# A change to a kernel

A Trainium2 kernel in Tile for eight cores. Each change is traced through the code before it is run; then its result is given, and at the end why.

## The inputs

From the reference program:

~~~python
kernel_name = 'mk_sandwich_d1_jaxref_r4_7fc7d1'
_drawn_inputs = setup_float32
def setup_float32(seed: int=0):
    np.random.seed(seed)
    _w = jnp.asarray
    def _L0_attn_setup():
        import jax, jax.numpy as jnp
        import numpy as np
        B, S, D = (2, 512, 256)
        H = 16
        HD = D // H
        SCALE = HD ** (-0.5)
        key = jax.random.key(0)
        ks = jax.random.split(key, 9)
        init = lambda k, shape: jax.random.normal(k, shape, dtype=jnp.float32) * (1.0 / np.sqrt(shape[-1]))
        return {'x': jax.random.normal(ks[0], (B, S, D), dtype=jnp.float32), 'wq': init(ks[1], (D, D)), 'bq': jnp.zeros((D,), jnp.float32), 'wk': init(ks[2], (D, D)), 'bk': jnp.zeros((D,), jnp.float32), 'wv': init(ks[3], (D, D)), 'bv': jnp.zeros((D,), jnp.float32), 'wo': init(ks[4], (D, D)), 'bo': jnp.zeros((D,), jnp.float32)}
    _L0_attn_in = _L0_attn_setup()
    def _L0_ffn_setup():
        import jax, jax.numpy as jnp
        import numpy as np
        TOP_K = 2
        key = jax.random.key(0)
        ks = jax.random.split(key, 6)
        B, S, D, E = (8, 1024, 256, 8)
        s = 1.0 / np.sqrt(D)
        return {'x': jax.random.normal(ks[0], (B, S, D), dtype=jnp.float32), 'Wr': jax.random.normal(ks[1], (D, E), dtype=jnp.float32) * s, 'br': jnp.zeros((E,), dtype=jnp.float32), 'W1': jax.random.normal(ks[2], (E, D, D), dtype=jnp.float32) * s, 'b1': jnp.zeros((E, D), dtype=jnp.float32), 'W2': jax.random.normal(ks[3], (E, D, D), dtype=jnp.float32) * s, 'b2': jnp.zeros((E, D), dtype=jnp.float32)}
    _L0_ffn_in = _L0_ffn_setup()
    _d = {'L0_attn_x': _L0_attn_in['x'], 'L0_attn_wq': _L0_attn_in['wq'], 'L0_attn_bq': _L0_attn_in['bq'], 'L0_attn_wk': _L0_attn_in['wk'], 'L0_attn_bk': _L0_attn_in['bk'], 'L0_attn_wv': _L0_attn_in['wv'], 'L0_attn_bv': _L0_attn_in['bv'], 'L0_attn_wo': _L0_attn_in['wo'], 'L0_attn_bo': _L0_attn_in['bo'], 'L0_ffn_Wr': _L0_ffn_in['Wr'], 'L0_ffn_br': _L0_ffn_in['br'], 'L0_ffn_W1': _L0_ffn_in['W1'], 'L0_ffn_b1': _L0_ffn_in['b1'], 'L0_ffn_W2': _L0_ffn_in['W2'], 'L0_ffn_b2': _L0_ffn_in['b2']}
    _x0 = _d['L0_attn_x']
    _d['L0_attn_x'] = jax.random.normal(jax.random.fold_in(jax.random.key(0), 1), (4, 2048, 256), dtype=_x0.dtype)
    del _x0
    return _d
def setup_float32(seed=0):
    import zlib
    import numpy as np
    out = dict(_drawn_inputs(seed))
    spreads = {'L0_attn_bq': (0.0, 0.1),
     'L0_attn_bk': (0.0, 0.1),
     'L0_attn_bv': (0.0, 0.1),
     'L0_attn_bo': (0.0, 0.1),
     'L0_ffn_br': (0.0, 0.1),
     'L0_ffn_b1': (0.0, 0.1),
     'L0_ffn_b2': (0.0, 0.1)}
    factors = {}
    for name, (base, spread) in spreads.items():
        noise = np.random.default_rng([zlib.crc32(name.encode()), seed]).standard_normal(out[name].shape)
        drawn = base * np.exp(spread * noise) if base else spread * noise
        out[name] = jnp.asarray(drawn.astype(out[name].dtype))
    for name, factor in factors.items():
        out[name] = (out[name] * factor).astype(out[name].dtype)
    return out
def setup_inputs():
    return {k: jnp.asarray(v).astype(jnp.bfloat16) for k, v in setup_float32(0).items()}
~~~

## The kernel

This version passes the check below.

~~~python
import contextlib
from collections import deque
import ml_dtypes
import numpy as np
import concourse.bass as bass
import concourse.tile as tile
from concourse import mybir
from concourse.masks import make_identity
BF = mybir.dt.bfloat16
F32 = mybir.dt.float32
U32 = mybir.dt.uint32
I32 = mybir.dt.int32
ACTF = mybir.ActivationFunctionType
ALU = mybir.AluOpType
AX = mybir.AxisListType
PSUM = bass.MemoryType.PSUM
ENG = mybir.EngineType
D = 256
H = 16
NU = 8
EPS = 1e-5
SBANKS = 3
SEGMENTS = [[0], [1, 2, 3, 4], [5, 6, 7]]
PHASES = [[0, 1, 2, 3, 4, 5], [6], [7]]
SENDS = [[0, 1, 2, 3, 4, 5], [6], [7]]
BIG = 3.0e38
SAFE = 280.0
def input_shard_spec():
    return {"L0_attn_x": (("core_a", "core_b"), None, None)}
def score_tiles():
    tiles, rot = [], 0
    for seg in SEGMENTS:
        streams = []
        for r in range(4):
            pieces = []
            for u in seg:
                for g in range(4):
                    pieces.append((u, 2 * u, 4 * g + r, 128, 0))
                for g in range(4):
                    pieces.append((u, 2 * u + 1, 4 * g + r, 64, 64))
                for j in range(2 * u):
                    for g in range(4):
                        pieces.append((u, j, 4 * g + r, 128, 0))
            banks, cur, used = [], [], 0
            for pc in pieces:
                if used + pc[3] > 512:
                    banks.append(cur)
                    cur, used = [], 0
                cur.append((used, pc))
                used += pc[3]
            banks.append(cur)
            streams.append(banks)
        order = []
        for i in range(max(len(s) for s in streams)):
            for r in range(4):
                if i < len(streams[r]):
                    order.append((r, streams[r][i]))
        tiles += [order[i : i + SBANKS] for i in range(0, len(order), SBANKS)]
    return tiles
def kernel(tc, ins, outs):
    nc = tc.nc
    out = outs[0]
    xs = ins["L0_attn_x"][0]
    with contextlib.ExitStack() as st:
        const = st.enter_context(tc.tile_pool(name="const", bufs=1))
        work = st.enter_context(tc.tile_pool(name="work", bufs=3))
        small = st.enter_context(tc.tile_pool(name="small", bufs=10))
        tmp = st.enter_context(tc.tile_pool(name="tmp", bufs=1))
        sqp = st.enter_context(tc.tile_pool(name="sqp", bufs=3))
        ppool = st.enter_context(tc.tile_pool(name="ppool", bufs=8))
        ps_s = st.enter_context(tc.tile_pool(name="ps_s", bufs=2, space=PSUM))
        ps_o = st.enter_context(tc.tile_pool(name="ps_o", bufs=1, space=PSUM))
        ps_m = st.enter_context(tc.tile_pool(name="ps_m", bufs=1, space=PSUM))
        st.enter_context(tc.manual_schedule(engines={ENG.PE, ENG.Activation, ENG.DVE, ENG.Pool}))
        xw = [const.tile([128, 2, D], BF, name=f"xw{i}") for i in range(8)]
        def load_x(i):
            src = xs[256 * i : 256 * i + 256, :]
            nc.sync.dma_start(out=xw[i][:], in_=src.rearrange("(j q) d -> q j d", q=128))
        wraw = {nm: const.tile([128, 2, D], BF, name=nm) for nm in ("wq", "wk", "wv", "wo")}
        def load_w(eng, nm):
            eng.dma_start(out=wraw[nm][:], in_=ins[f"L0_attn_{nm}"].rearrange("(k p) n -> p k n", p=128))
        braw = const.tile([1, 2, D], BF, name="braw")
        bv_bc = const.tile([128, D], BF, name="bv_bc")
        bo_bc = const.tile([128, D], BF, name="bo_bc")
        xown = const.tile([128, NU, D], BF, name="xown")
        x0c = const.tile([128, 2], BF, name="x0c")
        wr_b = const.tile([128, 2, 8], BF, name="wr_b")
        br_b = const.tile([1, 8], BF, name="br_b")
        maskc = const.tile([128, 64], BF, name="maskc")
        load_x(0)
        load_w(nc.sync, "wk")
        nc.gpsimd.dma_start(out=braw[:, 0, :], in_=ins["L0_attn_bq"][None, :])
        nc.gpsimd.dma_start(out=braw[:, 1, :], in_=ins["L0_attn_bk"][None, :])
        load_x(1)
        load_w(nc.sync, "wq")
        load_w(nc.sync, "wv")
        nc.sync.dma_start(out=bv_bc[:], in_=ins["L0_attn_bv"][None, :].to_broadcast([128, D]))
        k_ = np.arange(128)[:, None]
        q_ = np.arange(64)[None, :]
        mtab = np.stack([np.where(k_ <= q_, BIG, 0.0), np.where(k_ - 64 <= q_, BIG, 0.0)])
        mtab = nc.inline_tensor(mtab.astype(ml_dtypes.bfloat16), name="mtab")
        c_ = np.arange(256)[None, :]
        ftab = np.stack([np.where(c_ <= 128 * (k_ // 64) + 64 * p + k_ % 64, 0.0, -BIG) for p in range(2)])
        ftab = nc.inline_tensor(ftab.astype(ml_dtypes.bfloat16), name="ftab")
        fmask = const.tile([128, 256], BF, name="fmask")
        p_pe = nc.tensor.partition_id() % 2
        p_sp = nc.sync.partition_id() % 2
        nc.sync.dma_start(out=maskc[:], in_=mtab[bass.ds(p_sp, 1), :, :].rearrange("a p o -> p (a o)"))
        for i in range(2, 8):
            load_x(i)
        for v in range(2):
            src = xs.rearrange("(u s) d -> s u d", s=256)[bass.ds(p_sp * 64 + 128 * v, 64), :, :]
            nc.sync.dma_start(out=xown[64 * v : 64 * v + 64, :, :], in_=src)
        nc.sync.dma_start(out=fmask[:], in_=ftab[bass.ds(p_sp, 1), :, :].rearrange("a p o -> p (a o)"))
        load_w(nc.sync, "wo")
        nc.sync.dma_start(out=bo_bc[:], in_=ins["L0_attn_bo"][None, :].to_broadcast([128, D]))
        nc.sync.dma_start(
            out=x0c[:],
            in_=xs[0:1, :].rearrange("a (k p) -> p (a k)", p=128),
            allow_slow_non_contiguous=True,
        )
        nc.sync.dma_start(out=wr_b[:], in_=ins["L0_ffn_Wr"].rearrange("(k p) n -> p k n", p=128))
        nc.sync.dma_start(out=br_b[:], in_=ins["L0_ffn_br"][None, :])
        one1 = const.tile([1, 1], F32, name="one1")
        nc.vector.memset(one1[:], 1.0)
        actw = const.tile([1, 1], F32, name="actw")
        nc.scalar.activation(actw[:], one1[:], ACTF.Exp)
        zer = const.tile([128, 512], BF, name="zer")
        nc.vector.memset(zer[:], 0.0)
        wpad = {nm: const.tile([128, 2, 4, 4, 32], BF, name=nm + "p") for nm in ("wk", "wq")}
        nc.vector.memset(wpad["wk"][:], 0.0)
        nc.vector.memset(wpad["wq"][:], 0.0)
        ones16 = const.tile([H, 1], F32, name="ones16")
        nc.gpsimd.memset(ones16[:], 1.0)
        brow = const.tile([1, 2, 4, 4, 32], BF, name="brow")
        nc.gpsimd.memset(brow[:], 0.0)
        nc.gpsimd.memset(brow[:, 1, :, :, 16:17], 1.0)
        ones128 = const.tile([1, 128], BF, name="ones128")
        nc.gpsimd.memset(ones128[:], 1.0)
        onesq = const.tile([128, 128], F32, name="onesq")
        mhalf = const.tile([128, 8], F32, name="mhalf")
        nc.gpsimd.memset(mhalf[:], -0.5)
        one1b = const.tile([1, 1], BF, name="one1b")
        nc.gpsimd.memset(one1b[:], 1.0)
        ident = const.tile([128, 128], BF, name="ident")
        make_identity(nc, ident[:])
        nc.gpsimd.memset(onesq[:], 1.0)
        idle = ps_s.tile([128, SBANKS, 512], F32, name="s_ps", tag="s")
        def dummy(n):
            for i in range(n):
                nc.tensor.matmul(idle[:, 0, :], lhsT=zer[:, 0:128], rhs=zer[:], start=True, stop=True)
        dummy(8)
        for i, nm in ((1, "wk"), (0, "wq")):
            for kd in range(2):
                nc.scalar.copy(
                    wpad[nm][:, kd, :, :, 0:16],
                    wraw[nm][:, kd, :].rearrange("p (g h e) -> p g h e", g=4, h=4),
                )
            nc.scalar.copy(
                brow[:, i, :, :, 0:16], braw[:, i, :].rearrange("o (g h e) -> o g h e", g=4, h=4)
            )
        bqk = const.tile([128, 2, 4], F32, name="bqk")
        def bias_cols():
            bps = ps_o.tile([128, 8], F32, name="bps", tag="o")
            for i in range(2):
                for g in range(4):
                    nc.tensor.matmul(
                        bps[:, i * 4 + g : i * 4 + g + 1],
                        lhsT=brow[:, i, g, :, :].rearrange("o h e -> o (h e)"),
                        rhs=one1b[:],
                        start=True,
                        stop=True,
                    )
            nc.vector.tensor_copy(bqk[:].rearrange("p a g -> p (a g)"), bps[:])
        at_end = [None]
        def rstd_of(mv, n, eps=EPS):
            P = mv.shape[0]
            ve = small.tile([P, n], F32, name="ve", tag=f"ve{P}_{n}")
            rs = small.tile([P, n], F32, name="rs", tag=f"rs{P}_{n}")
            (nc.vector if at_end[0] is not None else nc.gpsimd).tensor_scalar(ve[:], mv[:, :, 1], eps, None, ALU.add)
            nc.gpsimd.tensor_tensor(rs[:], ve[:], mhalf[0:P, 0:n], ALU.pow)
            return rs
        def stats(src_list):
            P = src_list[0].shape[0]
            n = len(src_list)
            mv = small.tile([P, n, 2], F32, name="mv", tag=f"mv{P}_{n}")
            for i, s in enumerate(src_list):
                bs = small.tile([P, 6], F32, name="bs", tag=f"bs{P}")
                nc.vector.bn_stats(bs[:], s)
                nc.vector.bn_aggr(mv[:, i, :], bs[:])
            return mv
        startup = [True, 0]
        def misc(shape, dt, name):
            startup[1] ^= 1
            if startup[0] and not startup[1]:
                return ps_o.tile(shape, dt, name=name, tag="o")
            return ps_m.tile(shape, dt, name=name, tag="m")
        KT = [[const.tile([128, 2, 256], BF, name=f"KT{i}_{a}") for a in range(2)] for i in range(8)]
        QT = [const.tile([128, 4, 128], BF, name=f"QT{i}") for i in range(8)]
        VA = [const.tile([128, 2, H, 32], BF, name=f"VA{i}") for i in range(8)]
        norms = const.tile([128, 8, 3, 4, 4], F32, name="norms")
        sel = const.tile([128, 4], BF, name="sel")
        nc.vector.memset(sel[:], 0.0)
        for r in range(4):
            nc.vector.memset(sel[32 * r : 32 * r + 16, r : r + 1], 1.0)
        def project(i):
            mv = stats([xw[i][:, 0, :], xw[i][:, 1, :]])
            rs = rstd_of(mv, 2)
            yield 2, 0
            xn = work.tile([128, 2, D], BF, name="xn")
            for t in range(2):
                nc.vector.tensor_scalar(
                    xn[:, t, :], xw[i][:, t, :], mv[:, t, 0:1], rs[:, t : t + 1], ALU.subtract, ALU.mult
                )
            nc.gpsimd.memset(VA[i][:, :, :, 16:32], 1.0)
            yield 1, 1.0
            if i == 0:
                tp = ps_s.tile([128, 2, 256], BF, name="tp0", tag="s")[:]
            else:
                bank = misc([128, 512], F32, "tp")
                tp = bank[:, 0:256].bitcast(BF).rearrange("p (k t) -> p k t", k=2)
                copy_out = add_norms(bank[:, 256:512])
            for kd in range(2):
                for t in range(2):
                    nc.tensor.transpose(
                        tp[:, kd, t * 128 : t * 128 + 128], xn[:, t, kd * 128 : kd * 128 + 128], ident[:]
                    )
            xT = work.tile([128, 2, 256], BF, name="xT")
            nc.vector.tensor_copy(xT[:], tp)
            if i > 0:
                copy_out()
            own = xT[:].rearrange("p k (t v q) -> p k t v q", t=2, v=2)
            yield 1, 1.1
            def k_mm(kp, g):
                for kd in range(2):
                    nc.tensor.matmul(
                        kp,
                        lhsT=wpad["wk"][:, kd, g, :, :].rearrange("p h e -> p (h e)"),
                        rhs=xT[:, kd, :],
                        start=kd == 0,
                        stop=kd == 1,
                    )
            def q_mm(qp):
                for g in range(4):
                    for kd in range(2):
                        nc.tensor.matmul(
                            qp[:, g, :].rearrange("p (t q) -> p t q", t=2),
                            lhsT=wpad["wq"][:, kd, g, :, :].rearrange("p h e -> p (h e)"),
                            rhs=own[:, kd, :, bass.ds(p_pe, 1), :].rearrange("p t a q -> p t (a q)"),
                            start=kd == 0,
                            stop=kd == 1,
                        )
            def k_evac(kp, gp):
                nc.vector.tensor_tensor(
                    KT[i][gp][:],
                    kp,
                    bqk[:, 1, 2 * gp : 2 * gp + 2].unsqueeze(2).to_broadcast([128, 2, 256]),
                    ALU.add,
                )
            def q_evac(qp):
                nc.vector.tensor_tensor(
                    QT[i][:], qp, bqk[:, 0, :].unsqueeze(2).to_broadcast([128, 4, 128]), ALU.add
                )
            if i == 0:
                s1 = ps_s.tile([128, SBANKS, 512], F32, name="s_ps", tag="s")
                kp = s1[:, 0, :].rearrange("p (b t) -> p b t", b=2)
                k_mm(kp[:, 0, :], 2)
                k_mm(kp[:, 1, :], 3)
                k_evac(kp, 1)
                qp = ps_o.tile([128, 4, 128], F32, name="qp", tag="o")
                q_mm(qp)
                q_evac(qp)
                s2 = ps_s.tile([128, SBANKS, 512], F32, name="s_ps", tag="s")
                for g in range(2):
                    k_mm(s2[:, g, 0:256], g)
                for g in range(2):
                    nc.scalar.activation(
                        KT[i][0][:, g, :],
                        s2[:, g, 0:256],
                        ACTF.Identity,
                        bias=bqk[:, 1, g : g + 1],
                    )
            else:
                qp = misc([128, 4, 128], F32, "qp")
                q_mm(qp[:])
                q_evac(qp[:])
                for gp in range(2):
                    yield 1, 1.2
                    kp = misc([128, 2, 256], F32, "kp")
                    for g2 in range(2):
                        k_mm(kp[:, g2, :], gp * 2 + g2)
                    k_evac(kp[:], gp)
            yield 1, 1.2
            vp = misc([128, 2, 256], F32, "vp")
            for t in range(2):
                for kd in range(2):
                    nc.tensor.matmul(
                        vp[:, t, :],
                        lhsT=xT[:, kd, t * 128 : t * 128 + 128],
                        rhs=wraw["wv"][:, kd, :],
                        start=kd == 0,
                        stop=kd == 1,
                    )
            nc.vector.tensor_tensor(
                VA[i][:, :, :, 0:16],
                vp[:].rearrange("p t (h e) -> p t h e", h=H),
                bv_bc[:].rearrange("p (h e) -> p h e", h=H).unsqueeze(1).to_broadcast([128, 2, H, 16]),
                ALU.add,
            )
        def square(i):
            sqk = sqp.tile([128, 4, 256], BF, name="sqk")
            for gp in range(2):
                nc.gpsimd.tensor_tensor(sqk[:, 2 * gp : 2 * gp + 2, :], KT[i][gp][:], KT[i][gp][:], ALU.mult)
                yield 2, 0
            sqq = sqp.tile([128, 4, 128], BF, name="sqq")
            nc.gpsimd.tensor_tensor(sqq[:], QT[i][:], QT[i][:], ALU.mult)
            squares.append((i, sqk, sqq))
            yield 0, 0
        squares = []
        def add_norms(bank):
            copies = []
            for k in range(min(2, len(squares))):
                i, sqk, sqq = squares.pop(0)
                np_ = bank[:, 48 * k : 48 * k + 48].rearrange("p (a g r) -> p a g r", a=3, g=4)
                for a, sq in enumerate((sqk[:, :, 0:128], sqk[:, :, 128:256], sqq[:])):
                    for g in range(4):
                        nc.tensor.matmul(np_[:, a, g, :], lhsT=sq[:, g, :], rhs=sel[:], start=True, stop=True)
                copies.append((norms[:, i], np_))
            def copy_out():
                for dst, src in copies:
                    nc.vector.tensor_copy(dst, src)
            return copy_out
        W1 = [const.tile([128, 2, D], BF, name=f"W1_{k}") for k in range(2)]
        W2 = [const.tile([128, 2, D], BF, name=f"W2_{k}") for k in range(2)]
        b1c = const.tile([128, 2, 2], BF, name="b1c")
        b1f = const.tile([128, 2, 2], F32, name="b1f")
        b2r = const.tile([128, 2, D], BF, name="b2r")
        b2s = const.tile([128, D], F32, name="b2s")
        def split3(c):
            sp = work.tile([128, 2, 4], BF, name="sp3")
            r = work.tile([128, 2], F32, name="sp3r")
            nc.gpsimd.tensor_copy(sp[:, :, 0], c[:])
            nc.gpsimd.tensor_tensor(r[:], c[:], sp[:, :, 0], ALU.subtract)
            nc.gpsimd.tensor_copy(sp[:, :, 1], r[:])
            nc.gpsimd.tensor_tensor(r[:], r[:], sp[:, :, 1], ALU.subtract)
            nc.gpsimd.tensor_copy(sp[:, :, 2], r[:])
            return sp
        def col_times(sp, w, brow_):
            ps = ps_m.tile([128, 2, 4], F32, name="colps", tag="m")
            for m in range(2):
                ch = slice(m * 128, m * 128 + 128)
                nc.tensor.matmul(ps[:, m, 3:4], lhsT=brow_[:, ch], rhs=one1b[:], start=True, stop=True)
                for k in range(2):
                    nc.tensor.matmul(
                        ps[:, m, 0:3], lhsT=w[:, k, ch], rhs=sp[:, k, 0:3], start=k == 0, stop=k == 1
                    )
            c = work.tile([128, 2], F32, name="colc")
            nc.vector.tensor_reduce(c[:], ps[:], AX.X, ALU.add)
            return c
        def col_norm(c):
            sq = work.tile([128, 2, 2], F32, name="csq")
            nc.gpsimd.tensor_copy(sq[:, 0, :], c[:])
            nc.gpsimd.tensor_tensor(sq[:, 1, :], c[:], c[:], ALU.mult)
            yield 2, 0.7
            ps = ps_m.tile([128, 2, 2], F32, name="csum", tag="m")
            nc.tensor.matmul(
                ps[:].rearrange("p a k -> p (a k)"),
                lhsT=onesq[:],
                rhs=sq[:].rearrange("p a k -> p (a k)"),
                start=True,
                stop=True,
            )
            mo = work.tile([128, 2], F32, name="cmo")
            nc.vector.tensor_reduce(mo[:], ps[:], AX.X, ALU.add)
            nc.vector.tensor_scalar(mo[:], mo[:], 1.0 / D, None, ALU.mult)
            yield 1, 0
            ve = work.tile([128, 1], F32, name="cve")
            nc.gpsimd.tensor_tensor(ve[:], mo[:, 0:1], mo[:, 0:1], ALU.mult)
            nc.gpsimd.tensor_tensor(ve[:], mo[:, 1:2], ve[:], ALU.subtract)
            nc.gpsimd.tensor_scalar(ve[:], ve[:], EPS, None, ALU.add)
            rs = work.tile([128, 1], F32, name="crs")
            nc.gpsimd.tensor_tensor(rs[:], ve[:], mhalf[:, 0:1], ALU.pow)
            yield 2, 0
            n = work.tile([128, 2], F32, name="cn")
            nc.vector.tensor_scalar(n[:], c[:], mo[:, 0:1], rs[:], ALU.subtract, ALU.mult)
            return n
        def route():
            wr32 = const.tile([128, 2, 8], F32, name="wr32")
            x0f = const.tile([128, 2], F32, name="x0f")
            nc.gpsimd.tensor_copy(wr32[:], wr_b[:])
            nc.gpsimd.tensor_copy(x0f[:], x0c[:])
            yield 1, 0
            n = yield from col_norm(x0f)
            sp = split3(n)
            yield 2, 0.7
            c = col_times(sp, wraw["wv"], bv_bc[0:1, :])
            sp = split3(c)
            yield 2, 0.7
            c = col_times(sp, wraw["wo"], bo_bc[0:1, :])
            yield 1, 0
            n = yield from col_norm(c)
            x1 = const.tile([128, 2], F32, name="x10")
            nc.vector.tensor_tensor(x1[:], n[:], x0f[:], ALU.add)
            yield 1, 0
            n = yield from col_norm(x1)
            yield 2, 0.7
            lg = ps_m.tile([1, 8], F32, name="lg", tag="m")
            for k in range(2):
                nc.tensor.matmul(lg[:], lhsT=n[:, k : k + 1], rhs=wr32[:, k, :], start=k == 0, stop=k == 1)
            sc = work.tile([1, 8], F32, name="sc")
            nc.vector.tensor_tensor(sc[:], lg[:], br_b[:], ALU.add)
            mx = work.tile([1, 8], F32, name="mx")
            ix = const.tile([1, 8], U32, name="ix")
            nc.vector.max_with_indices(mx[:], ix[:], sc[:])
            for k in range(2):
                e = nc.values_load(ix[0:1, k : k + 1], engines=[ENG.SP], min_val=0, max_val=7)
                nc.sync.dma_start(
                    out=W1[k][:],
                    in_=ins["L0_ffn_W1"][bass.ds(e, 1), :, :].rearrange("a (k p) n -> p (a k) n", p=128),
                )
                nc.sync.dma_start(
                    out=W2[k][:],
                    in_=ins["L0_ffn_W2"][bass.ds(e, 1), :, :].rearrange("a (k p) n -> p (a k) n", p=128),
                )
                nc.sync.dma_start(
                    out=b1c[:, k, :],
                    in_=ins["L0_ffn_b1"][bass.ds(e, 1), :].rearrange("a (k p) -> p (a k)", p=128),
                    allow_slow_non_contiguous=True,
                )
                nc.sync.dma_start(
                    out=b2r[:, k, :], in_=ins["L0_ffn_b2"][bass.ds(e, 1), :].to_broadcast([128, D])
                )
            yield 5, 0
            nc.gpsimd.tensor_copy(b1f[:], b1c[:])
            nc.gpsimd.tensor_tensor(b2s[:], b2r[:, 0, :], b2r[:, 1, :], ALU.add)
        tiles = score_tiles()
        nt = len(tiles)
        onat = [const.tile([128, D], BF, name=f"onat{u}") for u in range(NU)]
        npieces = [sum(1 for tl in tiles for _, b in tl for _, pc in b if pc[0] == u) for u in range(NU)]
        need_pair = [max(pc[0] for _, b in tl for _, pc in b) for tl in tiles]
        pe_cols = [0]
        def emit_qk(t, fill=0):
            ps = ps_s.tile([128, SBANKS, 512], F32, name="s_ps", tag="s")
            while fill > 0:
                w = min(fill, 512)
                nc.tensor.matmul(ps[:, 0, 0:w], lhsT=zer[:, 0:128], rhs=zer[:, 0:w], start=True, stop=True)
                fill -= w
            n = max(len(b) for _, b in tiles[t])
            for s in range(n):
                for bi, (r, bank) in enumerate(tiles[t]):
                    if s < len(bank):
                        off, (u, j, h, w, q0) = bank[s]
                        g = h // 4
                        nc.tensor.matmul(
                            ps[:, bi, off : off + w],
                            lhsT=KT[j // 2][g // 2][32 * r : 32 * r + 32, g % 2, (j % 2) * 128 : (j % 2) * 128 + 128],
                            rhs=QT[u][32 * r : 32 * r + 32, g, q0 : q0 + w],
                            start=True,
                            stop=True,
                        )
            return ps
        def emit_exp(t, ps, pt=None):
            if pt is None:
                pt = ppool.tile([128, SBANKS, 512], BF, name="pt")
            fills = [sum(pc[3] for _, pc in bank) for _, bank in tiles[t]]
            if all(f == fills[0] for f in fills):
                nb, f = len(fills), fills[0]
                nc.scalar.activation(pt[:, 0:nb, 0:f], ps[:, 0:nb, 0:f], ACTF.Exp, scale=0.25)
            else:
                for bi, f in enumerate(fills):
                    nc.scalar.activation(pt[:, bi, 0:f], ps[:, bi, 0:f], ACTF.Exp, scale=0.25)
            return pt
        def emit_mask(t, pt):
            runs = []
            for bi, (r, bank) in enumerate(tiles[t]):
                mine_, i = [], 0
                while i < len(bank):
                    off, (u, j, h, w, q0) = bank[i]
                    n = 1
                    while i + n < len(bank) and bank[i + n][1][3] == w and bank[i + n][1][1] == j:
                        n += 1
                    if j >= 2 * u:
                        mine_.append((off, n, w))
                    i += n
                runs.append(mine_)
            if all(x == runs[0] for x in runs):
                todo = [(0, len(runs), x) for x in runs[0]]
            else:
                todo = [(bi, 1, x) for bi, xs_ in enumerate(runs) for x in xs_]
            for bi, nb, (off, n, w) in todo:
                v = pt[:, bi : bi + nb, off : off + n * w].rearrange("p b (n w) -> p b n w", w=w)[:, :, :, 0:64]
                m = maskc[:].unsqueeze(1).unsqueeze(1).to_broadcast([128, nb, n, 64])
                nc.vector.tensor_tensor(v, v, m, ALU.min)
        oacc = {}
        done = [0] * NU
        avq = deque()
        redo_q = deque()
        shared_acc = [None]
        def emit_av(upto, limit=10000, queue=None):
            queue = avq if queue is None else queue
            if queue and queue[0][0] <= upto:
                cur = min(e[4][0] for e in queue)
                todo = [e for e in queue if e[0] <= upto and e[4][0] == cur][:limit]
                todo.sort(key=lambda e: -e[4][3])
                pe_cols[0] += 32 * len(todo)
                for e in todo:
                    queue.remove(e)
                    t, pt, bi, off, (u, j, h, w, q0) = e
                    if u not in oacc:
                        oacc[u] = shared_acc[0] or ps_o.tile([128, H, 32], F32, name="oacc", tag="o")
                    nc.tensor.matmul(
                        oacc[u][q0 : q0 + w, h, :],
                        lhsT=pt[:, bi, off : off + w],
                        rhs=VA[j // 2][:, j % 2, h, :],
                        start=done[u] == 0,
                        stop=done[u] == npieces[u] - 1,
                        skip_group_check=True,
                    )
                    done[u] += 1
                if done[cur] < npieces[cur]:
                    return None
                return cur
            return None
        normed = set()
        def normalise(u):
            normed.add(u)
            rc = work.tile([128, H], F32, name="rc")
            nc.vector.reciprocal(rc[:], oacc[u][:, :, 16])
            nc.vector.tensor_tensor(
                onat[u][:].rearrange("p (h e) -> p h e", h=H),
                oacc[u][:, :, 0:16],
                rc[:].unsqueeze(2).to_broadcast([128, H, 16]),
                ALU.mult,
            )
        cnti = const.tile([1, 1], I32, name="cnti")
        def oversize():
            yield 1, 0.6
            while squares:
                add_norms(ps_m.tile([128, 512], F32, name="np", tag="m"))()
            mk = tmp.tile([128, 2, 4, 4], F32, name="mk")
            mk2 = tmp.tile([128, 2, H], BF, name="mk2")
            for a in range(2):
                nc.vector.tensor_reduce(
                    mk[:, a], norms[:, :, a].rearrange("p i g r -> p g r i"), AX.X, ALU.max
                )
            nc.vector.tensor_tensor(
                mk2[:, 0, :].rearrange("p (g r) -> p g r", g=4), mk[:, 0], mk[:, 1], ALU.max
            )
            nc.vector.tensor_reduce(
                mk2[:, 1, :].rearrange("p (g r) -> p g r", g=4),
                norms[:, :, 2].rearrange("p i g r -> p g r i"),
                AX.X,
                ALU.max,
            )
            yield 1, 0.8
            tp = ps_m.tile([H, 2, 128], BF, name="tpn", tag="m")
            for a in range(2):
                nc.tensor.transpose(tp[:, a, :], mk2[:, a, :], ident[:])
            mx = work.tile([H, 2], F32, name="mxn")
            nc.vector.tensor_reduce(mx[:], tp[:], AX.X, ALU.max)
            over = work.tile([H, 1], F32, name="over")
            nc.vector.tensor_tensor(over[:], mx[:, 0:1], mx[:, 1:2], ALU.mult)
            nc.vector.tensor_scalar(over[:], over[:], SAFE * SAFE, None, ALU.is_gt)
            yield 1, 0.6
            cnt = ps_m.tile([1, 1], F32, name="cnt", tag="m")
            nc.tensor.matmul(cnt[:], lhsT=over[:], rhs=ones16[:], start=True, stop=True)
            nc.vector.tensor_copy(cnti[:], cnt[:])
        def shift_by_max(u):
            mx = work.tile([128, 4, 4], F32, name="rowmax")
            for h in range(H):
                g, r = h // 4, h % 4
                parts = work.tile([128, 4], F32, name="rowpart")
                n = 0
                for i0 in range(0, u, 6):
                    k = min(6, u - i0)
                    s = ps_s.tile([128, SBANKS, 512], F32, name="s_ps", tag="s")
                    flat = s[:].rearrange("p a b -> p (a b)")
                    for i in range(i0, i0 + k):
                        nc.tensor.matmul(
                            flat[:, 256 * (i - i0) : 256 * (i - i0) + 256],
                            lhsT=QT[u][32 * r : 32 * r + 32, g, :],
                            rhs=KT[i][g // 2][32 * r : 32 * r + 32, g % 2, :],
                            start=True,
                            stop=True,
                        )
                    nc.vector.tensor_reduce(parts[:, n : n + 1], flat[:, 0 : 256 * k], AX.X, ALU.max)
                    n += 1
                s = ps_s.tile([128, SBANKS, 512], F32, name="s_ps", tag="s")
                nc.tensor.matmul(
                    s[:, 0, 0:256],
                    lhsT=QT[u][32 * r : 32 * r + 32, g, :],
                    rhs=KT[u][g // 2][32 * r : 32 * r + 32, g % 2, :],
                    start=True,
                    stop=True,
                )
                sm = tmp.tile([128, 256], F32, name="smask")
                nc.vector.tensor_tensor(sm[:], s[:, 0, 0:256], fmask[:], ALU.add)
                nc.vector.tensor_reduce(parts[:, n : n + 1], sm[:], AX.X, ALU.max)
                nc.vector.tensor_reduce(mx[:, g, r : r + 1], parts[:, 0 : n + 1], AX.X, ALU.max)
            spread = tmp.tile([128, 4, 4, 32], BF, name="spread")
            nc.vector.memset(spread[:], 0.0)
            nc.vector.tensor_scalar(spread[:, :, :, 16], mx[:], -1.0, None, ALU.mult)
            tp = ps_m.tile([128, 4, 128], BF, name="tpx", tag="m")
            for g in range(4):
                nc.tensor.transpose(tp[:, g, :], spread[:, g].rearrange("p r e -> p (r e)"), ident[:])
            nc.vector.tensor_tensor(QT[u][:], QT[u][:], tp[:], ALU.add)
        def redo(ntiles):
            kept = dict(oacc), list(done)
            oacc.clear()
            done[:] = [0] * NU
            open_ = [u for u in kept[0] if u not in normed]
            shared_acc[0] = kept[0][open_[0]] if open_ else None
            waiting = {(e[0], e[2], e[3]) for e in avq}
            flying = {e[0] for e in avq}
            for u in range(NU):
                shift_by_max(u)
            for t in range(ntiles):
                pt = emit_exp(t, emit_qk(t), pts[t] if t in flying else None)
                emit_mask(t, pt)
                for bi, (r, bank) in enumerate(tiles[t]):
                    for off, pc in bank:
                        if (t, bi, off) not in waiting:
                            redo_q.append((t, pt, bi, off, pc))
                ended = emit_av(t, queue=redo_q)
                while ended is not None:
                    if ended in normed:
                        normalise(ended)
                    if ended in PHASES[0]:
                        for _ in post_attn(ended):
                            pass
                    ended = emit_av(t, queue=redo_q)
            assert not redo_q and done == kept[1]
            ffn_up(0)
            oacc.clear()
            oacc.update(kept[0])
            shared_acc[0] = None
        x1 = [const.tile([128, D], F32, name=f"x1_{u}") for u in range(NU)]
        phase_of = {u: (i, ph.index(u)) for i, ph in enumerate(PHASES) for u in ph}
        hin = [const.tile([128, 2, 128 * len(ph)], BF, name=f"hin{i}") for i, ph in enumerate(PHASES)]
        def transpose2(src, dst, spare=False):
            if spare:
                tp = ps_o.tile([128, 2, 128], BF, name="tp2o", tag="o")
            else:
                tp = ps_m.tile([128, 2, 128], BF, name="tp2", tag="m")
            for k in range(2):
                nc.tensor.transpose(tp[:, k, :], src[:, k * 128 : k * 128 + 128], ident[:])
            nc.vector.tensor_copy(dst, tp[:])
        def post_attn(u):
            oT = work.tile([128, 2, 128], BF, name="oT")
            transpose2(onat[u], oT[:])
            yield 1, 0.9
            ap = ps_m.tile([128, D], F32, name="ap", tag="m")
            for k in range(2):
                nc.tensor.matmul(ap[:], lhsT=oT[:, k, :], rhs=wraw["wo"][:, k, :], start=k == 0, stop=k == 1)
            z = work.tile([128, D], F32, name="z")
            nc.vector.tensor_tensor(z[:], ap[:], bo_bc[:], ALU.add)
            mv = stats([z[:]])
            rs = rstd_of(mv, 1)
            yield 2, 0
            zn = work.tile([128, D], F32, name="zn")
            nc.vector.tensor_scalar(zn[:], z[:], mv[:, 0, 0:1], rs[:, 0:1], ALU.subtract, ALU.mult)
            nc.vector.tensor_tensor(x1[u][:], zn[:], xown[:, u, :], ALU.add)
            mv2 = stats([x1[u][:]])
            rs2 = rstd_of(mv2, 1)
            yield 2, 0
            xn1 = work.tile([128, D], BF, name="xn1")
            nc.vector.tensor_scalar(xn1[:], x1[u][:], mv2[:, 0, 0:1], rs2[:, 0:1], ALU.subtract, ALU.mult)
            yield 2, 0.8
            i, ui = phase_of[u]
            transpose2(xn1, hin[i][:, :, ui * 128 : ui * 128 + 128])
        mvx = const.tile([128, 1, 2], F32, name="mvx")
        vxe = const.tile([128, 1], F32, name="vxe")
        def own_stats(u):
            bs = small.tile([128, 6], F32, name="bs", tag="bs128")
            nc.vector.bn_stats(bs[:], xown[:, u, :])
            nc.vector.bn_aggr(mvx[:, 0, :], bs[:])
            nc.vector.tensor_scalar(vxe[:], mvx[:, 0, 1:2], EPS, None, ALU.add)
        def post_attn_end(u):
            oT = work.tile([128, 2, 128], BF, name="oT")
            transpose2(onat[u], oT[:])
            z = end_bias(ps_m, "m", [bo_bc[0:1, :]])
            for k in range(2):
                nc.tensor.matmul(z, lhsT=oT[:, k, :], rhs=wraw["wo"][:, k, :], start=False, stop=k == 1)
            mv = stats([z])
            rs = rstd_of(mv, 1)
            prod = work.tile([128, D], F32, name="zn")
            cov = small.tile([128, 1], F32, name="cov", tag="cov")
            nc.vector.scalar_tensor_tensor(
                prod[:], z, mv[:, 0, 0:1], xown[:, u, :], ALU.subtract, ALU.mult, accum_out=cov[:]
            )
            nc.vector.tensor_scalar(cov[:], cov[:], 2.0 / D, None, ALU.mult)
            yield
            var = small.tile([128, 1], F32, name="var", tag="var")
            rs2 = small.tile([128, 1], F32, name="rs2", tag="rs2")
            nc.vector.tensor_scalar(var[:], mv[:, 0, 1:2], rs[:, 0:1], cov[:], ALU.mult, ALU.add)
            nc.vector.tensor_scalar(var[:], var[:], rs[:, 0:1], vxe[:], ALU.mult, ALU.add)
            nc.gpsimd.tensor_tensor(rs2[:], var[:], mhalf[:, 0:1], ALU.pow)
            zn = work.tile([128, D], F32, name="zn")
            nc.vector.tensor_scalar(zn[:], z, mv[:, 0, 0:1], rs[:, 0:1], ALU.subtract, ALU.mult)
            nc.vector.tensor_tensor(x1[u][:], zn[:], xown[:, u, :], ALU.add)
            xn1 = work.tile([128, D], BF, name="xn1")
            nc.vector.tensor_scalar(xn1[:], x1[u][:], mvx[:, 0, 0:1], rs2[:], ALU.subtract, ALU.mult)
            i, ui = phase_of[u]
            transpose2(xn1, hin[i][:, :, ui * 128 : ui * 128 + 128], spare=True)
        def end_bias(pool, tag, rows):
            z = pool.tile([128, SBANKS, 512] if tag == "s" else [128, 512], F32, name="zend_" + tag, tag=tag)
            z = z[:, 0, 0:D] if tag == "s" else z[:, 0:D]
            for k, row in enumerate(rows):
                nc.tensor.matmul(z, lhsT=ones128[:], rhs=row, start=k == 0, stop=False)
            return z
        every = [const.tile([128, 8, len(ph), D], BF, name=f"ev{i}") for i, ph in enumerate(SENDS)]
        mine = [const.tile([128, len(ph), D], BF, name=f"mine{i}") for i, ph in enumerate(SENDS)]
        send_of = {u: (i, ph.index(u)) for i, ph in enumerate(SENDS) for u in ph}
        hT = [const.tile([128, 4, 128 * len(ph)], BF, name=f"hT{i}") for i, ph in enumerate(PHASES)]
        def ffn_up(i):
            nc.scalar.activation(actw[:], one1[:], ACTF.Gelu)
            n = 128 * len(PHASES[i])
            per = min(4, (SBANKS * 512) // n)
            for m0 in range(0, 4, per):
                s = ps_s.tile([128, SBANKS, 512], F32, name="s_ps", tag="s")
                flat = s[:].rearrange("p a b -> p (a b)")
                for km in range(m0, m0 + per):
                    k, m = km // 2, km % 2
                    c = 0
                    while c < n:
                        pos = (km - m0) * n + c
                        w = min(n - c, 512 - pos % 512)
                        for kd in range(2):
                            nc.tensor.matmul(
                                flat[:, pos : pos + w],
                                lhsT=W1[k][:, kd, m * 128 : m * 128 + 128],
                                rhs=hin[i][:, kd, c : c + w],
                                start=kd == 0,
                                stop=kd == 1,
                            )
                        c += w
                for km in range(m0, m0 + per):
                    k, m = km // 2, km % 2
                    pos = (km - m0) * n
                    nc.scalar.activation(
                        hT[i][:, km, :], flat[:, pos : pos + n], ACTF.Gelu, bias=b1f[:, k, m : m + 1]
                    )
        def ffn_down(i):
            def apply(z, mv, rs, u):
                si, ui = send_of[u]
                zn = work.tile([128, D], F32, name="zn")
                nc.vector.tensor_scalar(zn[:], z[:], mv[:, 0, 0:1], rs[:, 0:1], ALU.subtract, ALU.mult)
                nc.gpsimd.tensor_tensor(mine[si][:, ui, :], zn[:], x1[u][:], ALU.add)
            prev = None
            for ui, u in enumerate(PHASES[i]):
                fp = ps_m.tile([128, D], F32, name="fp", tag="m")
                for km in range(4):
                    nc.tensor.matmul(
                        fp[:],
                        lhsT=hT[i][:, km, ui * 128 : ui * 128 + 128],
                        rhs=W2[km // 2][:, km % 2, :],
                        start=km == 0,
                        stop=km == 3,
                    )
                z = work.tile([128, D], F32, name="z")
                nc.vector.tensor_tensor(z[:], fp[:], b2s[:], ALU.add)
                if prev:
                    apply(*prev)
                mv = stats([z[:]])
                prev = (z, mv, rstd_of(mv, 1, eps=4 * EPS), u)
                yield 1, (1.0 if ui + 1 < len(PHASES[i]) else 0)
            apply(*prev)
        def ffn_down_end(i):
            (u,) = PHASES[i]
            z = end_bias(*((ps_m, "m") if i == 2 else (ps_s, "s")), [b2r[0:1, k, :] for k in range(2)])
            yield
            for km in range(4):
                nc.tensor.matmul(
                    z, lhsT=hT[i][:, km, :], rhs=W2[km // 2][:, km % 2, :], start=False, stop=km == 3
                )
            yield
            mv = stats([z])
            rs = rstd_of(mv, 1, eps=4 * EPS)
            yield
            zn = work.tile([128, D], F32, name="zn")
            nc.vector.tensor_scalar(zn[:], z, mv[:, 0, 0:1], rs[:, 0:1], ALU.subtract, ALU.mult)
            nc.vector.tensor_tensor(mine[send_of[u][0]][:, 0, :], zn[:], x1[u][:], ALU.add)
        outv = out.rearrange("b (u v p i) d -> p v i b u d", u=8, v=2, p=2)
        def gather(i):
            ph = SENDS[i]
            u0, nu = ph[0], len(ph)
            with tc.collective(
                replica_groups=[list(range(8))], shared_outs=[every[i][:]], sems=1
            ) as cc:
                (recv,) = cc.sems
                inc = cc.remote_dma_broadcast_einops(
                    every[i][:].rearrange("p r u d -> p r (u d)"),
                    mine[i][:].rearrange("p u d -> p (u d)"),
                    remote_sem=recv,
                    repeat="R p f -> S p R f",
                )
                cc.wait_inc(recv, inc, acquire=[every[i][:]])
            src = every[i][:].rearrange("p (b a) u d -> a p b u d", a=2)
            for v in range(2):
                for a in range(2):
                    o, f = outv[a, v, :, :, u0 : u0 + nu, :], src[a, 64 * v : 64 * v + 64]
                    if nu == 1:
                        eng = nc.sync
                        if i == len(SENDS) - 1 and a:
                            eng = nc.gpsimd if v else nc.scalar
                        eng.dma_start(out=o[:, :, 0, :], in_=f[:, :, 0, :])
                    else:
                        for b in range(4):
                            nc.sync.dma_start(out=o[:, b], in_=f[:, b])
        p0, p1 = project(0), project(1)
        next(p0)
        next(p1)
        next(p0)
        bias_cols()
        next(p0)
        next(p1)
        next(p0)
        next(p1)
        scores, pts = {}, {}
        def issue_exp(t):
            pts[t] = emit_exp(t, scores.pop(t))
            for bi, (r, bank) in enumerate(tiles[t]):
                for off, pc in bank:
                    avq.append((t, pts[t], bi, off, pc))
        scores[0] = emit_qk(0)
        issue_exp(0)
        p2 = project(2)
        next(p2)
        next(p1)
        scores[1] = emit_qk(1)
        next(p1)
        next(p1)
        next(p2)
        LAG = 3
        misc_free = [0.0]
        class Side:
            def __init__(self, task, at, cost, prio, kind):
                self.task, self.at, self.cost, self.prio, self.kind = task, at, cost, prio, kind
                self.steps = 0
            def step(self, t):
                self.steps += 1
                pe_cols[0] += int(900 * self.cost - 300) if self.cost and self.kind[0] != "route" else 0
                if self.cost:
                    misc_free[0] = max(misc_free[0], t) + self.cost
                try:
                    gap, self.cost = next(self.task)
                    self.at = t + gap
                    return True
                except StopIteration:
                    return False
        side = [Side(project(i) if i > 2 else p2, 1 if i == 2 else LAG, 0, 0.1 * i, ("pair", i)) for i in range(2, 8)]
        side[0].steps = 2
        side.insert(0, Side(p0, 0, 1.2, 0, ("pair", 0)))
        side.insert(1, Side(p1, 0, 1.2, 0, ("pair", 1)))
        side[0].steps = side[1].steps = 6
        side.append(Side(route(), 20, 0, 1.5, ("route",)))
        side.append(Side(oversize(), 0, 0, 1, ("flag",)))
        phase_done = {i: 0 for i in range(len(PHASES))}
        up_next = 0
        def finished(e, t):
            side.remove(e)
            if e.kind[0] == "pair":
                side.append(Side(square(e.kind[1]), max(t + 1, 8 + 3 * e.kind[1]), 0, 1, ("square",)))
            elif e.kind[0] == "post":
                phase_done[phase_of[e.kind[1]][0]] += 1
            elif e.kind[0] == "down":
                gather(e.kind[1])
        def force(pair, steps, t):
            for e in list(side):
                if e.kind[0] == "pair" and e.kind[1] <= pair:
                    while e.steps < steps:
                        if not e.step(t):
                            finished(e, t)
                            break
                    misc_free[0] = min(misc_free[0], t + 1)
        t, ended = 0, None
        while t < nt:
            if t >= 1:
                emit_mask(t - 1, pts[t - 1])
            skip_av = ended is not None
            if ended is not None:
                normalise(ended)
                side.append(Side(post_attn(ended), t + 1, 0.8, 2 if ended < 7 else 1, ("post", ended)))
            if t + 1 < nt:
                force(need_pair[t + 1], 6, t)
                want = 1280 - 384 - pe_cols[0]
                if t + 1 not in scores:
                    scores[t + 1] = emit_qk(t + 1, 128 * max(0, -(-want // 128)) if t > 0 else 0)
                pe_cols[0] = 0
            if t == LAG:
                startup[0] = False
                misc_free[0] = t
            if 0 <= t - LAG < nt:
                force(need_pair[t - LAG], 7, t)
            if t == nt - 1:
                assert phase_done[1] == 1
                own_stats(NU - 1)
            ended = None if skip_av else emit_av(t - min(LAG, nt - t), 18 if t + 3 < nt else 36)
            active = [e for e in side if e.kind[0] == "pair"][: 3 if t < LAG else 2] + [
                e for e in side if e.kind[0] not in ("pair", "flag")
            ]
            if not any(e.kind[0] in ("pair", "square") for e in side):
                active += [e for e in side if e.kind[0] == "flag"]
            ran_misc = 0
            for e in sorted(active, key=lambda e: (e.cost == 0, e.prio)):
                if e.at > t:
                    continue
                if e.cost and (ran_misc >= min(2, t + 1) if t < LAG else ran_misc or misc_free[0] > t + 0.3):
                    continue
                ran_misc += e.cost > 0
                if not e.step(t):
                    finished(e, t)
            if t + 1 < nt:
                issue_exp(t + 1)
            if up_next < len(PHASES) and phase_done[up_next] == len(PHASES[up_next]):
                if up_next == 0 and not any(e.kind[0] == "route" for e in side):
                    ffn_up(up_next)
                    tc.mark_branch_hint_location(
                        "guard", "LikelyTaken", engines=[ENG.PE, ENG.Activation, ENG.DVE, ENG.Pool]
                    )
                    over = nc.values_load(
                        cnti[0:1, 0:1],
                        engines=[ENG.PE, ENG.Activation, ENG.DVE, ENG.Pool],
                        min_val=0,
                        max_val=H,
                    )
                    with tc.If(over > 0, label="guard"):
                        redo(t + 2)
                    side.append(Side(ffn_down(up_next), t + 1, 1.0, 1, ("down", up_next)))
                    up_next += 1
            t += 1
        emit_mask(nt - 1, pts[nt - 1])
        if ended is not None:
            normalise(ended)
            side.append(Side(post_attn(ended), nt, 0.8, 2, ("post", ended)))
        for e in list(side):
            while e.step(nt):
                pass
            finished(e, nt)
        while emit_av(nt) is None:
            pass
        normalise(NU - 1)
        ffn_up(1)
        at_end[0] = True
        post, down6, down7 = post_attn_end(NU - 1), ffn_down_end(1), ffn_down_end(2)
        next(post)
        fill = ps_o.tile([128, 512], F32, name="fill", tag="o")
        def end_fill(n):
            for _ in range(n):
                nc.tensor.matmul(fill[:], lhsT=zer[:, 0:128], rhs=zer[:], start=True, stop=True)
        next(down6)
        end_fill(2)
        next(down6)
        end_fill(3)
        for _ in post:
            pass
        next(down6)
        for _ in down6:
            pass
        next(down7)
        gather(1)
        ffn_up(2)
        for _ in down7:
            pass
        gather(2)
~~~

## The check

Each version is built for the chip and then run in the instruction-level simulator with its race detector on. The run must end, and the outputs must be finite and agree with the reference within bounds. A version can fail by a data race, a semaphore race, a deadlock, NaN or inf, wrong values, a read of memory that it has not written, or a refusal by the build. The simulator fills memory that was never written with NaN and refuses most reads of bytes that still belong to an earlier tile. Tile gives a tile its slot at its first write; tiles of one tag take their slots in the order in which the code first writes them, while other ready work may be reordered; a deadlock over slots is found when the kernel is built.

## Change 1, to the kernel above

~~~diff
--- before.py
+++ after.py
@@ -361,7 +361,7 @@
             sq = work.tile([128, 2, 2], F32, name="csq")
             nc.gpsimd.tensor_copy(sq[:, 0, :], c[:])
             nc.gpsimd.tensor_tensor(sq[:, 1, :], c[:], c[:], ALU.mult)
-            yield 2, 0.7
+            yield 3, 0.7
             ps = ps_m.tile([128, 2, 2], F32, name="csum", tag="m")
             nc.tensor.matmul(
                 ps[:].rearrange("p a k -> p (a k)"),
@@ -380,7 +380,7 @@
             nc.gpsimd.tensor_scalar(ve[:], ve[:], EPS, None, ALU.add)
             rs = work.tile([128, 1], F32, name="crs")
             nc.gpsimd.tensor_tensor(rs[:], ve[:], mhalf[:, 0:1], ALU.pow)
-            yield 2, 0
+            yield 3, 0
             n = work.tile([128, 2], F32, name="cn")
             nc.vector.tensor_scalar(n[:], c[:], mo[:, 0:1], rs[:], ALU.subtract, ALU.mult)
             return n
@@ -392,10 +392,10 @@
             yield 1, 0
             n = yield from col_norm(x0f)
             sp = split3(n)
-            yield 2, 0.7
+            yield 4, 0.7
             c = col_times(sp, wraw["wv"], bv_bc[0:1, :])
             sp = split3(c)
-            yield 2, 0.7
+            yield 4, 0.7
             c = col_times(sp, wraw["wo"], bo_bc[0:1, :])
             yield 1, 0
             n = yield from col_norm(c)
@@ -853,7 +853,7 @@
         side.insert(0, Side(p0, 0, 1.2, 0, ("pair", 0)))
         side.insert(1, Side(p1, 0, 1.2, 0, ("pair", 1)))
         side[0].steps = side[1].steps = 6
-        side.append(Side(route(), 20, 0, 1.5, ("route",)))
+        side.append(Side(route(), 14, 0, 1.5, ("route",)))
         side.append(Side(oversize(), 0, 0, 1, ("flag",)))
         phase_done = {i: 0 for i in range(len(PHASES))}
         up_next = 0
~~~

### Trace

1. Diff, hunk by hunk.
 - `col_norm`: gap before `csum` (tag "m") goes 2→3, and gap before `cn` goes 2→3. `csq` and `crs` live longer.
 - `route`: the two gaps after `split3` go 2→4. `sp3` (tag in `work`, 3 slots) lives longer.
 - `Side(route(), 20, ...)` becomes 14.
 - No shape, index, bank, semaphore or operand changes; only emission order does.

2. Tile count. Each r has 768 columns in segment 0, or 2 banks: 8 banks, 3 tiles. Segment 1 has 26 banks per r: 104, 35 tiles. Segment 2 has 41: 164, 55 tiles. So `nt` = 93. In segment 2, u=5 fills 11.5 banks per r (ends in tile 53) and u=6 ends after 25 per r (tile 71).

3. Does a start at t=14 read early? `x0c` and `wr_b` are written by DMAs emitted before the loop, and `wr32`/`x0f` are copied from them in the first step. The writers precede the readers, so Tile orders them. Closed.

4. When does the first costed step run? `sorted(active, key=lambda e: (e.cost == 0, e.prio))` puts pairs (0.2 to 0.7) before route (1.5), and `misc_free[0] > t + 0.3` limits the slot. By hand from t=3: pair 2 ends at 6, pair 3 near 12, pair 4 near 19, pair 5 near 25, pair 6 near 32, pair 7 near 38. Route's first `csum` therefore waits until about t=40 from either start; the earlier start gains almost nothing, while the longer gaps cost.

5. Route from 40: 41, 44 (`split3`), 48. The flag task starts at 45 once `square(7)` is done, has costs at 46, 47, 48 and priority 1, so the first `col_times` slips to 49. Then 53, 54, 57, 58, 61, 62, 65, 66, 69, 71 (`lg`), 76 (end). With the old gaps it ends near 66.

6. Is `cnti` written before `values_load`? The flag task ends at about 48, well before 76. Closed by `nc.vector.tensor_copy(cnti[:], cnt[:])`.

7. Phase 0: tile 53 is drained at t=56, `post_attn(5)` starts at 58 and ends near 65. The guard needs `not any(e.kind[0] == "route" for e in side)`, so `ffn_up(0)` and `redo` move from about 66 to about 76. Now u=6 matters: ended at 74, normalised at 75, `post_attn(6)` first stepped at 76, before route's uncosted last step. Its `oT` can be live across the `If`.

8. Does the held `oT` block the body? `redo` runs `post_attn` for six units, each writing `oT` from 3 slots; one is held by a reader after the `If`. Slots come from a free pool, so two remain, and each body `oT` is read in its own unit. `redo` likewise rotates `pt` tiles past those held for `avq`. No cycle.

9. Does `redo` stay consistent when built? Unit 7 may be open: `open_` takes units not in `normed`, so only 7; `shared_acc` is its tile. `waiting` excludes the queued pieces, so `done == kept[1]` holds. A `redo(78)` bound is within `tiles` and within issued `pts`.

10. If taken, the branch would leave `post_attn(6)` with an old `oT`. Is it taken? With normalised x and weights scaled 1/16, squared head norms average about 16 and peak at some tens; a product above 280² = 78400 is out of reach. `over` is 0.

11. Does the assertion at t=92 hold? `ffn_down(0)`, priority 1, takes the slot at 77 to 82, starving `post_attn(6)` (priority 2). Then `ap` at 83, 85, 87, and the last transpose at 89. `phase_done[1] == 1` holds with about three ticks spare. This is the narrowest margin found.

12. `z` slots there: `ffn_down` holds its previous `z` until `apply` at 83, and post adds one; 3 slots suffice. `gather(0)` is emitted near 83, still before `gather(1)`.

13. Route's own tags: are three slots enough? Each `csq`, `crs`, `cn`, `sp3` is consumed before the generator goes on to the next, and every "m" tile is evacuated inside its step. Longer gaps hold nothing in PSUM. Weights: `W1`, `W2`, `b1c`, `b2r` are loaded at 71 and `b2s` is formed at 76, before `ffn_up(0)` in the same tick. Closed.

14. Weighing: only order moves. The riskiest effect is the later guard meeting unit 6's tail; the free slots for `oT` and the count to t=89 against 92 close it. Forecast: a pass, with residual risk in the hand-counted schedule.

Verdict before the run: it passes the check (chance of passing: 81 in 100).

### Result

The version deadlocked.

~~~text
concourse.bass_interp.DeadlockException: Deadlock detected!
Tile z_5334 (needed by I-3562, BassTileConditionalBlock from kernel.py::927) is waiting for a slot of tag 'z' (without tag= or offset=, a tile's tag is its name) of pool 'work' (bufs=3); only 1 of that tag's slots is held (by z_3508), but this control-flow block can't start until as many are free as its body uses.
If the tiles on a line above must be live at the same time, raise bufs= for their tag or give some of them another tag.
Core 0, ins I-7712, InstMatmult from kernel.py::454 deadlocked waiting for instruction I-5242, InstTensorTensor from kernel.py::606 to complete in instruction I-7712
Core 0, ins I-7712, InstMatmult from kernel.py::454 deadlocked waiting for instruction I-7701, InstMatmult from kernel.py::729 to start in instruction I-7712
Core 0, ins I-7712, InstMatmult from kernel.py::454 deadlocked waiting for instruction I-3562, BassTileConditionalBlock from kernel.py::927 to start in instruction I-7712
Core 0, ins I-7713, InstMatmult from kernel.py::454 deadlocked waiting for instruction I-5242, InstTensorTensor from kernel.py::606 to complete in instruction I-7713
Core 0, ins I-7713, InstMatmult from kernel.py::454 deadlocked waiting for instruction I-7712, InstMatmult from kernel.py::454 to start in instruction I-7713
Core 0, ins I-7713, InstMatmult from kernel.py::454 deadlocked waiting for instruction I-7701, InstMatmult from kernel.py::729 to start in instruction I-7713
Core 0, ins I-7714, InstMatmult from kernel.py::454 deadlocked waiting for instruction I-7712, InstMatmult from kernel.py::454 to start in instruction I-7714
Core 0, ins I-7714, InstMatmult from kernel.py::454 deadlocked waiting for instruction I-77
~~~

## Why change 1 failed

Another version passed the same check. Against the failing version:

~~~diff
--- before.py
+++ after.py
@@ -853,7 +853,7 @@
         side.insert(0, Side(p0, 0, 1.2, 0, ("pair", 0)))
         side.insert(1, Side(p1, 0, 1.2, 0, ("pair", 1)))
         side[0].steps = side[1].steps = 6
-        side.append(Side(route(), 14, 0, 1.5, ("route",)))
+        side.append(Side(route(), 8, 0, 0.05, ("route",)))
         side.append(Side(oversize(), 0, 0, 1, ("flag",)))
         phase_done = {i: 0 for i in range(len(PHASES))}
         up_next = 0
@@ -897,7 +897,10 @@
                 own_stats(NU - 1)
             ended = None if skip_av else emit_av(t - min(LAG, nt - t), 18 if t + 3 < nt else 36)
             active = [e for e in side if e.kind[0] == "pair"][: 3 if t < LAG else 2] + [
-                e for e in side if e.kind[0] not in ("pair", "flag")
+                e
+                for e in side
+                if e.kind[0] not in ("pair", "flag")
+                and (e.kind[0] != "post" or e.kind[1] in PHASES[0] or up_next > 0)
             ]
             if not any(e.kind[0] in ("pair", "square") for e in side):
                 active += [e for e in side if e.kind[0] == "flag"]
~~~

The message supplies the rule: a control-flow block "can't start until as many are free as its body uses". `with tc.If(over > 0, label="guard"):` encloses `redo`, which drains `post_attn` for each of the six units of `PHASES[0]`. Each writes `z`, so the body needs all three `z` slots of `work`. One is held by `z_3508`, by elimination unit 6's: only `post_attn` and `ffn_down` write that tag, the units of `PHASES[0]` are finished, and `ffn_down` is appended only after the block.

`post_attn(6)` writes `z`, then stops at `yield 2, 0`. The reader that frees it, `zn`, is emitted after the If, and `tc.manual_schedule` lists the DVE. The block waits for the slot, while the slot waits for an instruction behind the block.

The longer gaps caused this. From the first `csum`, route's gaps sum to 35 instead of 26, so by the trace's count the guard moved from about t=66, before unit 6's tail existed, to the ticks where it is half emitted. Only that timing protected the passing kernel.

Hunk 2 rules the held slot out: unit 6's post step is withheld until `up_next > 0`, which follows the If. Hunk 1 starts route earlier with priority 0.05, ahead of the pairs, so by the trace's gaps route ends before phase 0 does and the guard comes before unit 6's post step exists; on that count it removes the held slot as well. Whether either hunk suffices alone was not run.

On a chip. The build stops while the instructions are being ordered, so no program exists and nothing reaches a chip.

The trace in hindsight. Step 8 went wrong. It asked the right question, whether a tile of `post_attn(6)` held across the `If` blocks the body, but closed it with "Slots come from a free pool, so two remain, and each body `oT` is read in its own unit". That assumes the body takes slots one at a time. The message states that the block needs its whole usage free before it starts; six units against `bufs=3` need all three. On the trace's own schedule the held `oT` already breaks that.

Step 7's guard at 76 is likely a tick or two early. By its count `z` is written at 77 and `zn` at 79, so a held `z` puts the guard at 77 or 78. Step 12 counted `z` only for the later `ffn_down` and never at the guard. Step 14 repeats step 8's error. Steps 2 and 5 recount correctly from their stated starting point.

The code shows a half-emitted generator and a body reusing its tags; the whole-body slot rule is in the message.

To carry over. When a change shifts the emission tick of a `tc.If`, list every tile written before it and last read after it that the body does not itself use, and check that its tag's other slots are still as many as the whole body uses, up to `bufs`.
